# A change to a kernel

A Trainium2 kernel in raw Bass. Each change is traced through the code before it is run; then its result is given, and at the end why.

## The inputs

From the reference program:

~~~python
kernel_name = 'mk_seq_postln_d1_jaxref_r8_88bb48'
~~~

The reference program's inputs, by name, type and shape:

~~~text
L0_attn_X: float32 [8, 256, 256]
L0_attn_ln_g: float32 [256]
L0_attn_ln_b: float32 [256]
L0_attn_Wq: float32 [256, 256]
L0_attn_bq: float32 [256]
L0_attn_Wk: float32 [256, 256]
L0_attn_bk: float32 [256]
L0_attn_Wv: float32 [256, 256]
L0_attn_bv: float32 [256]
L0_attn_Wo: float32 [256, 256]
L0_attn_bo: float32 [256]
L0_ffn_gate_w: float32 [64, 256]
L0_ffn_gate_up_proj: float32 [64, 256, 192]
L0_ffn_down_proj: float32 [64, 96, 256]
L0_ffn_shared_gate_w: float32 [192, 256]
L0_ffn_shared_up_w: float32 [192, 256]
L0_ffn_shared_down_w: float32 [256, 192]
~~~

## The kernel

This version passes the check below. Parts that the changes do not touch are left out, as marked.

~~~python
from contextlib import ExitStack
import numpy as np
import concourse.bass as bass
from concourse import mybir
ALU = mybir.AluOpType
ACT = mybir.ActivationFunctionType
AX = mybir.AxisListType.X
F32 = mybir.dt.float32
BF16 = mybir.dt.bfloat16
U32 = mybir.dt.uint32
P = 128
D = 256
KD = D // P
NB = 8
S = 256
TILES = S // P
NT = NB * TILES
T = NB * S
NH = 16
DH = D // NH
HH = P // DH
E = 64
TOPK = 6
CAP = 64
FI = 96
# ... lines 26 to 29 left out
EPS = 1e-5
Q_SCALE = DH ** -0.5
COPIES = ((0, 3), (3, 2), (5, 1))
STACK = 6 * DH
NEGMAX = 3
# ... lines 35 to 40 left out
ROW = C_DEST + 8
AWAY = 65536.0
CHOOSE_STEPS = 11
# ... lines 44 to 47 left out
def moe_block_kernel(nc, io):
    with ExitStack() as ctx:
        def sb(name, shape, dt=F32):
            return ctx.enter_context(nc.sbuf_tensor(name, shape, dt))
        def sem(name):
            return ctx.enter_context(nc.semaphore(name))
# ... lines 54 to 62 left out
        before = sb("before", [P, P], BF16)
# ... lines 64 to 67 left out
        neg_half = sb("neg_half", [P, TILES])
        own_slot = sb("own_slot", [P, 1])
        wq = sb("wq", [P, KD, D])
        wk = sb("wk", [P, KD, D])
# ... lines 72 to 75 left out
        cols = sb("cols", [P, 8])
# ... lines 77 to 80 left out
        x_all = sb("x_all", [P, NT, D])
        stats1 = sb("stats1", [P, TILES, 6])
        mv1 = sb("mv1", [P, TILES, 2])
        ve1 = sb("ve1", [P, TILES])
        rstd1 = sb("rstd1", [P, TILES])
        xn = sb("xn", [P, TILES, D])
        xnT = sb("xnT", [P, KD, S])
        parts = sb("parts", [P, 4, 3, S], BF16)
        rest = sb("rest", [P, 4, S])
        qs = sb("qs", [STACK + NEGMAX, 2, NH, S], BF16)
        ks = sb("ks", [STACK + NEGMAX, 2, NH, S], BF16)
        vs = sb("vs", [P, 2, TILES, NH, 2 * DH])
        negmax = sb("negmax", [P, TILES, NH])
        negmax_rest = sb("negmax_rest", [P, TILES, NH])
        negmax_part = sb("negmax_part", [P, TILES, 3, NH], BF16)
        negmaxT = sb("negmaxT", [3 * NH, S], BF16)
# ... lines 97 to 105 left out
        row = sb("row", [P, 2, TILES, ROW])
# ... lines 107 to 142 left out
        gxT = z[:].rearrange("p i (k q) -> p i k q", k=KD)
        half_sum = xn[:]
        result = rest[:]
        weights_flat = wgu[:].rearrange("p n e k i -> p (n e k i)")
        routed = weights_flat[:, 0:RRING * TOPK * D].rearrange("p (c j d) -> p c j d", c=RRING, j=TOPK)
        y = weights_flat[:, RRING * TOPK * D:(RRING * TOPK + 4) * D].rearrange("p (c d) -> p c d", c=4)
        psM = [ctx.enter_context(nc.psum_tensor(f"psM{i}", [P, 512], F32)) for i in range(2)]
# ... lines 150 to 155 stand in the diff
        small_in = sem("small_in")
        bias3_in = sem("bias3_in")
        filled = sem("filled")
        x_in = sems("x_in", 3)
        consts = sem("consts")
        pool_step = sem("pool_step")
        setup_v = sem("setup_v")
        route_init = sem("route_init")
        bias_split = sem("bias_split")
        stats1_done = sem("stats1_done")
        mv1_done = sem("mv1_done")
        ve1_done = sem("ve1_done")
        rstd1_done = sem("rstd1_done")
        xn_done = sem("xn_done")
        xT_ps = sem("xT_ps")
        xnT_done = sem("xnT_done")
        qk_ps = sem("qk_ps")
        part1_done = sem("part1_done")
        rest_done = sem("rest_done")
        part2_done = sem("part2_done")
        part3_done = sem("part3_done")
        v_ps = sem("v_ps")
        vs_done = sem("vs_done")
        parts_out = sems("parts_out", 2)
        stack_in = sems("stack_in", 2)
        peak_ps = sem("peak_ps")
        peak_read = sem("peak_read")
        negmax_step = sem("negmax_step")
        negmaxT_ps = sem("negmaxT_ps")
        negmaxT_done = sem("negmaxT_done")
# ... lines 186 to 203 left out
        hraw_done = sem("hraw_done")
# ... lines 205 to 207 left out
        rank_read = sem("rank_read")
# ... lines 209 to 244 left out
        def count(b, per, k):
            it, c = b
            v = per * c + k
            return v if it is None else it * (2 * per) + v
        def count_half(b, per, k):
            it, c = b
            v = per * (c // 2) + k
            return v if it is None else it * per + v
        def wait(eng, s, value):
            if isinstance(value, int) and value <= 0:
                return
            eng.wait_ge(s, value)
        def wait_alone(eng, s, value):
            if isinstance(value, int) and value <= 0:
                return
            eng.wait_ge(s, value)
            if not isinstance(value, int):
                eng.nop(nofuse=True)
        def later(b, n):
            return (b[0], b[1] + n)
        def par(b):
            return b[1] % 2
        def tile_of(b, t):
# ... lines 268 to 274 stand in the diff
                for i in range(2, 4):
                    at(it, i)
            for i in range(NB - 2, NB + 2):
# ... lines 278 to 304 left out
        def nth(p, per, k):
            it, c = p
            v = per * c + k
            return v if it is None else it * (WRING * per) + v
        def nth_slot(p, ring, per, k):
            it, c = p
# ... lines 311 to 314 left out
        def _(sp):
# ... lines 316 to 332 left out
            def stack(b):
                wait_alone(sp, stack_in[par(b)], count_half(b, 16 * 12, 0))
                wait_alone(sp, part3_done, count(b, 2, 2))
                sp.dma_start(parts_d[par(b)].rearrange("m c p t -> p (m c) t"),
                             parts[:].rearrange("p m c t -> p (m c) t")).then_inc(parts_out[par(b)], 16)
                wait_alone(sp, parts_out[par(b)], count_half(b, 16, 16))
                wait_alone(sp, score_ps, count(b, 12, -12))
                src = parts_d[par(b)].rearrange("m c (d h) t -> m (c d) (h t)", h=HH)
                for m in range(2):
                    heads = slice(HH * m, HH * m + HH)
                    for part, (c0, n) in enumerate(COPIES):
                        sp.dma_start(qs[DH * c0:DH * (c0 + n), par(b), heads, :],
                                     src[m, 0:DH * n]).then_inc(stack_in[par(b)], 16)
                        sp.dma_start(ks[DH * c0:DH * (c0 + n), par(b), heads, :],
                                     src[2 + m, DH * part:DH * (part + 1)].unsqueeze(0).broadcast_to(
                                         (n, DH, HH * S))).then_inc(stack_in[par(b)], 16)
            def negmax_rows(b):
                wait_alone(sp, negmaxT_done, count(b, 1, 1))
# ... lines 351 to 357 stand in the diff
                    negmax_rows(m)
            run(sp, step)
            for i in range(2):
                sp.wait_ge(sent[i], 16 * CLEARS + 16 * 6 * TILES * NB // 2)
# ... lines 362 to 398 left out
            for c in range(4):
                sp.wait_ge(out_out[c], 16 * NT // 4)
# ... lines 401 to 406 stand in the diff
            g.memset(upper[:], 0.0).then_inc(pool_step, 1)
            g.memset(neg_half[:], -0.5).then_inc(consts, 1)
# ... lines 409 to 422 left out
                   allow_small_or_imprecise_dtypes=True).then_inc(consts, 1)
            for i in range(2):
# ... lines 425 to 430 stand in the diff
            gu_rows = io["gate_up"].rearrange("(n e) (k p) i -> n p e k i", e=2, p=P)
            dn_rows = io["down"].rearrange("(n e) i d -> n i e d", e=2)
# ... lines 433 to 438 left out
            per_part = T * TOPK // P * D
            for lo in range(0, per_part, 12 * blank):
# ... lines 441 to 451 stand in the diff
                wait(pool, ve2_done, count(b, 1, 1))
                g.tensor_tensor(rstd2[:], ve2[:], neg_half[:], ALU.pow).then_inc(rstd2_done, 1)
            def dispatch(b, t):
                if t == 0:
                    wait_alone(pool, sent[par(b)], count_half(b, 16 * 6 * TILES, 16 * CLEARS))
                    dest = row[:, par(b), :, C_DEST:C_DEST + 8]
                    g.tensor_scalar(dest, dest, float(2 * TOPK * S), None, ALU.add).then_inc(dest_cols, 1)
                    wait_alone(pool, dest_cols, count(b, 1, 1))
                    wait_alone(pool, x1_done, count(b, TILES, TILES))
                    wait_alone(pool, route_step, count(b, ROUTE_STEPS, ROUTE_STEPS))
                for j in range(TOPK):
                    g.indirect_dma_start(
                        out=slots_d, out_offset=bass.IndirectOffsetOnAxis(
# ... lines 465 to 480 stand in the diff
            pool.wait_ge(filled, 16 * fills)
            def scatter(p):
# ... lines 483 to 490 left out
            for n in range(NT):
                i = n % 2
                pool.wait_ge(mv3_done, n + 1)
                g.tensor_scalar(ve3[:, i:i + 1], mv3[:, i, 1:2], EPS, None, ALU.add).then_inc(ve3_done, 1)
                pool.wait_ge(ve3_done, n + 1)
                g.tensor_tensor(rstd3[:, n % 4:n % 4 + 1], ve3[:, i:i + 1], neg_half[:, 0:1], ALU.pow).then_inc(
                    rstd3_done, 1)
        @block.scalar
        def _(act):
            s = nc.scalar
            act.wait_ge(small_in, 32)
            def transpose_out(b):
# ... lines 503 to 530 stand in the diff
                        wait(act, pv_ps, count(b, 4, max(grp - 1, 0)))
                    s.activation(probs[:, grp % 2, 512 * j:512 * (j + 1)], psE[u % 2][:],
                                 ACT.Exp).then_inc(exp_done, 1)
            def negmax_out(b):
                wait(act, negmaxT_ps, count(b, 1, 1))
# ... lines 536 to 542 stand in the diff
                s.copy(x1T[:].rearrange("p k t -> p (k t)"), psG[0][:]).then_inc(x1T_done, 1)
            def gate_out(b):
                for t in range(TILES):
                    wait(act, gate_ps, count(b, 2, t + 1))
                    wait(act, route_step, count(b, ROUTE_STEPS, 0))
                    s.copy(logits[:, t], psG[1 - t][:, 0:E]).then_inc(logits_done, 1)
                    s.copy(hraw[:, bass.ds(tile_of(b, t), 1)].rearrange("p o n -> p (o n)"),
                           psG[1 - t][:, E:E + 2 * SI]).then_inc(hraw_done, 1)
            def keep_x1(b):
                wait(act, x1_done, count(b, TILES, TILES))
                s.copy(x_all[:, bass.ds(tile_of(b, 0), TILES)], row[:, par(b), :, 0:D]).then_inc(x1_kept, 1)
# ... lines 554 to 577 stand in the diff
                wait(act, h_done, count(b, TILES, t - 1))
                s.activation(h_gate[:, t], hraw[:, bass.ds(tile_of(b, t), 1), 0:SI].rearrange("p o n -> p (o n)"),
                             ACT.Silu).then_inc(h_silu, 1)
            def shared_T(b, t):
                wait(act, hT_ps, count(b, TILES, t + 1))
                wait(act, sd_ps, count(b, TILES, t - 1))
                s.copy(hT[:, t].rearrange("p c q -> p (c q)"), psM[t][0:FI, 0:2 * P]).then_inc(hT_done, 1)
            tile_steps(act, shared, shared_T)
            def rows_T(p):
# ... lines 587 to 589 left out
                s.copy(gxT[:, i].rearrange("p k q -> p (k q)"), psG[i][:, 0:D]).then_inc(gT_done, 1)
            def gates(p):
# ... lines 592 to 594 left out
                s.activation(gate[:, i], psO[i][:, 0:FI], ACT.Silu).then_inc(silu_done, 1)
            def outputs_high(p):
# ... lines 597 to 599 left out
                s.activation(eo[CAP:2 * CAP, c], psE[i][CAP:2 * CAP, 0:D], ACT.Copy,
                             scale=gx[CAP:2 * CAP, c, bass.ds(nth(p, 2, C_PROB + 1), 1)]).then_inc(eo_high, 1)
# ... lines 602 to 612 left out
            for n in range(NT):
# ... lines 614 to 616 left out
                s.activation(result[:, n % 4], y[:, n % 4], ACT.Identity, bias=shift3[:, i:i + 1],
                             scale=rstd3[:, n % 4:n % 4 + 1]).then_inc(result_done, 1)
# ... lines 619 to 627 stand in the diff
            v.tensor_scalar(cols[:, 4:6], cols[:, 4:6], Q_SCALE, None, ALU.mult).then_inc(setup_v, 1)
            rest_row = bias_rest[:]
            v.tensor_copy(bias_part[:, 0], bias_row[:]).then_inc(bias_split, 1)
            dve.wait_ge(bias_split, 1)
            v.tensor_tensor(rest_row, bias_row[:], bias_part[:, 0], ALU.subtract).then_inc(bias_split, 1)
# ... lines 633 to 635 left out
            v.tensor_tensor(rest_row, rest_row, bias_part[:, 1], ALU.subtract).then_inc(bias_split, 1)
            dve.wait_ge(bias_split, 4)
            v.tensor_copy(bias_part[:, 2], rest_row).then_inc(bias_split, 1)
            dve.wait_ge(consts, 10)
# ... lines 640 to 682 stand in the diff
                wait(dve, negmaxT_ps, count(b, 1, 0))
                v.tensor_copy(negmax_part[:, :, 0], negmax[:]).then_inc(negmax_step, 1)
                wait(dve, negmax_step, count(b, 4, 1))
                v.tensor_tensor(negmax_rest[:], negmax[:], negmax_part[:, :, 0], ALU.subtract).then_inc(
# ... lines 687 to 690 left out
                v.tensor_tensor(negmax_part[:, :, 2], negmax_rest[:], negmax_part[:, :, 1],
                                ALU.subtract).then_inc(negmax_step, 1)
            SUM_ROWS = [DH + i % DH for i in range(2 * DH)]
            def normalise(b, grp):
                if grp == 0:
                    wait_alone(dve, wo_ps, count(b, 1, 0))
                wait_alone(dve, pv_ps, count(b, 4, grp + 1))
                v.stream_shuffle(rowsum[:], psO[grp % 2][:, 0:S], SUM_ROWS).then_inc(rowsum_done, 1)
                wait(dve, rowsum_done, count(b, 4, grp + 1))
                v.reciprocal(rinv[:], rowsum[:]).then_inc(rinv_done, 1)
                wait(dve, rinv_done, count(b, 4, grp + 1))
                v.tensor_tensor(oT[:, grp], psO[grp % 2][:, 0:S], rinv[:], ALU.mult).then_inc(oT_done, 1)
            def norm_mid(b):
                wait(dve, wo_ps, count(b, 1, 1))
                v.tensor_tensor(z[:], psG[0][:].rearrange("p (t d) -> p t d", t=TILES), x_tiles(b),
                                ALU.add).then_inc(z_done, 1)
                wait(dve, z_done, count(b, 1, 1))
                for t in range(TILES):
                    v.bn_stats(stats2[:, t], z[:, t]).then_inc(stats2_done, 1)
                wait_alone(dve, stats2_done, count(b, TILES, TILES))
                for t in range(TILES):
                    v.bn_aggr(mv2[:, t], stats2[:, t]).then_inc(mv2_done, 1)
            def norm_mid_end(b):
                wait(dve, rstd2_done, count(b, 1, 1))
                wait(dve, sent[par(b)], count_half(b, 16 * 6 * TILES, 16 * CLEARS))
                wait(dve, x1_kept, count(b, 1, -1))
                for t in range(TILES):
                    v.tensor_scalar(row[:, par(b), t, 0:D], z[:, t], mv2[:, t, 0:1], rstd2[:, t:t + 1],
                                    ALU.subtract, ALU.mult).then_inc(x1_done, 1)
            def route_signals(b, done):
                def chained(ins):
                    done[0] += 1
                    ins.then_inc(route_step, 1)
                    wait_alone(dve, route_step, count(b, ROUTE_STEPS, done[0]))
                def loose(ins):
                    done[0] += 1
                    ins.then_inc(route_step, 1)
                return chained, loose
            def choose(b):
                r = row[:, par(b)]
                chained, loose = route_signals(b, [0])
# ... lines 732 to 737 left out
                chained(v.reciprocal(linv[:], lsum[:]))
                chained(v.tensor_tensor(r[:, :, C_PROB:C_PROB + E], lexp[:],
                                        linv[:].unsqueeze(2).broadcast_to((P, TILES, E)), ALU.mult))
                loose(v.max(top8[:, 0], r[:, 0, C_PROB:C_SENT + SENT]))
                chained(v.max(top8[:, 1], r[:, 1, C_PROB:C_SENT + SENT]))
                loose(v.match_replace(left[:, 0], top8[:, 0], r[:, 0, C_PROB:C_SENT + SENT], -1.0))
# ... lines 744 to 756 stand in the diff
                loose(v.max(r[:, 0, C_SLOT:C_SLOT + 8], slot[:, 0]))
                chained(v.max(r[:, 1, C_SLOT:C_SLOT + 8], slot[:, 1]))
# ... lines 759 to 790 stand in the diff
            dve.wait_ge(x1_kept, NB)
            def shared(b, t):
                wait(dve, h_silu, count(b, TILES, t + 1))
                wait(dve, hT_ps, count(b, TILES, t - 1))
                v.tensor_tensor(h[:, t], h_gate[:, t],
                                hraw[:, bass.ds(tile_of(b, t), 1), SI:2 * SI].rearrange("p o n -> p (o n)"),
                                ALU.mult).then_inc(h_done, 1)
            def shared_out(b, t):
                wait(dve, sd_ps, count(b, TILES, t + 1))
                v.tensor_tensor(x_tiles(b, t), psE[t][:, 0:D], x_tiles(b, t), ALU.add).then_inc(sh_done, 1)
            tile_steps(dve, shared, shared_out)
            def destinations(p):
                c = p[1] % GRING
                wait_alone(dve, slots_in[c], nth_slot(p, GRING, 16, 16))
                v.tensor_scalar(own_slot[:], own_slot[:], float(P), None, ALU.add).then_inc(dest_step, 1)
# ... lines 806 to 847 left out
            for n in range(NT):
# ... lines 849 to 854 left out
                v.tensor_tensor(y[:, n % 4], psE[i][:, 0:D], half_sum[:, i], ALU.add).then_inc(y_done, 1)
                dve.wait_ge(y_done, n + 1)
                v.bn_stats(stats3[:, i], y[:, n % 4]).then_inc(stats3_done, 1)
                dve.wait_ge(stats3_done, n + 1)
                v.bn_aggr(mv3[:, i], stats3[:, i]).then_inc(mv3_done, 1)
# ... lines 860 to 863 left out
        def _(pe):
            mm = nc.tensor.matmul
# ... lines 866 to 911 stand in the diff
                               ks[0:STACK, i, 4 * u + j, 0:P], start=j == 0, stop=False, skip_group_check=True)
                        out, mask = bank[:].rearrange("p (h k) -> p h k", h=4), (P, 4, P)
                    else:
                        for j in range(2):
                            mm(bank[:, j * S:(j + 1) * S], qs[0:STACK, i, 2 * (u - 4) + j, P:S],
                               ks[0:STACK, i, 2 * (u - 4) + j, :], start=j == 0, stop=False,
                               skip_group_check=True)
# ... lines 919 to 932 stand in the diff
                i = par(b)
                grp, j = divmod(u, 3)
                if u == 0:
                    wait(pe, negmax_in[i], count_half(b, 48, 48))
                wait(pe, exp_done, count(b, 12, max(u - 1, 0)))
                for n in range(2 if j < 2 else 4):
                    h_, width, q0 = (4 * grp + 2 * j + n, S, 0) if j < 2 else (4 * grp + n, P, P)
                    keys = slice(0, P) if j < 2 else slice(P, S)
                    mm(psE[u % 2][:, n * width:(n + 1) * width], ks[:, i, h_, keys], qs[:, i, h_, q0:S],
                       start=n == 0, stop=False, skip_group_check=True)
                out = psE[u % 2][:].rearrange("p (h q) -> p h q", h=2 if j < 2 else 4)[:, :, 0:P]
                mm(out, ident_bf[:], lower[:].unsqueeze(1).broadcast_to((P, 2 if j < 2 else 4, P)), start=False,
                   stop=True, skip_group_check=True).then_inc(score_ps, 1)
            def weighted(b, grp):
# ... lines 947 to 952 stand in the diff
                    mm(bank[32 * j:32 * j + 32, 0:S], vs[:, i, 0, 4 * grp + j], probs[:, grp % 2, j * S:(j + 1) * S],
                       start=True, stop=False, skip_group_check=True)
                for j in range(4):
                    ins = mm(bank[32 * j:32 * j + 32, P:S], vs[:, i, 1, 4 * grp + j],
# ... lines 957 to 971 stand in the diff
                ins = mm(out, ones_bf[0:3, :], bias3[:, 1], start=False, stop=True)
                if t == TILES - 1:
                    ins.then_inc(wo_ps, 1)
            def x1_T(b):
                wait(pe, x1_done, count(b, TILES, TILES))
                for k in range(KD):
                    for t in range(TILES):
                        ins = nc.tensor.transpose(psG[0][:, k * S + t * P:k * S + (t + 1) * P],
                                                  row[:, par(b), t, k * P:(k + 1) * P], ident[:])
                ins.then_inc(x1T_ps, 1)
            def gate_project(b, f, r):
                wait(pe, x1T_done, count(b, 1, 1))
                if f:
                    wait(pe, vs_done, count(f, 1, 1))
                elif r:
                    wait(pe, rank_read, count(r, 1, 2))
                for t in range(TILES):
                    for k in range(KD):
# ... lines 990 to 1041 stand in the diff
            def shared_T(b, t):
                wait(pe, h_done, count(b, TILES, t + 1))
                wait(pe, hT_done, count(b, TILES, t - 1))
                for c in range(2):
                    ins = nc.tensor.transpose(psM[t][0:FI, c * P:(c + 1) * P], h[:, t, c * FI:(c + 1) * FI],
                                              ident[:])
                ins.then_inc(hT_ps, 1)
            def shared_down(b, t):
                wait(pe, hT_done, count(b, TILES, t + 1))
                wait(pe, sh_done, count(b, TILES, t - 1))
                for c in range(2):
                    ins = mm(psE[t][:, 0:D], hT[:, t, c], wsd[:, c], start=c == 0, stop=c == 1)
                ins.then_inc(sd_ps, 1)
# ... lines 1055 to 1061 left out
            def rows_T(p):
# ... lines 1063 to 1065 left out
                for k in range(KD):
                    ins = nc.tensor.transpose(psG[i][:, k * P:(k + 1) * P], gx[:, c, k * P:(k + 1) * P], ident[:])
                ins.then_inc(gT_ps, 1)
            def gate_up(p):
# ... lines 1070 to 1073 left out
                for k in range(KD):
                    for e in range(2):
                        ins = mm(psO[i][CAP * e:CAP * (e + 1), 0:2 * FI], gxT[:, i, k, CAP * e:CAP * (e + 1)],
# ... lines 1077 to 1083 left out
            def down(p):
# ... lines 1085 to 1088 left out
                for e in range(2):
                    ins = mm(psE[i][CAP * e:CAP * (e + 1), 0:D], hidT[:, i, CAP * e:CAP * (e + 1)], wdn[:, c, e],
# ... lines 1091 to 1104 left out
            for n in range(NT):
# ... lines 1106 to 1112 left out
                for j in range(3):
                    ins = mm(psE[i][:, 0:D], ident[:], routed[:, c, j], start=False, stop=j == 2)
# ... lines 1115 to 1145 left out
~~~

## The check

Each version is built for the chip and then run in the instruction-level simulator with its race detector on. The run must end, and the outputs must be finite and agree with the reference within bounds. A version can fail by a data race, a semaphore race, a deadlock, NaN or inf, wrong values, a read of memory that it has not written, or a refusal by the build. The simulator fills memory that was never written with NaN and refuses most reads of bytes that still belong to an earlier tile. The race detector takes semaphore waits and drains, with what follows from them, as order. Queue order serves between TensorE's matmuls and transposes, except in the row-tile case below; on another engine it does not order a compute instruction's write after an earlier compute instruction's read, whatever the distance. It also counts as data races, when nothing orders them, two engines on one PSUM bank and 32-partition quadrant, reads included; two matmuls from different row tiles of one tiling mode into one bank and quadrant; and two Pool instructions in which different Q7 cores both read or both write the same 16 partitions, the cores being counted from each operand's start partition. A wait on an engine's compute instruction covers its earlier compute instructions. Most reads of SBUF or PSUM bytes last written under another tensor's name are refused, padding included.

## Change 1, to the kernel above

~~~diff
--- before.py
+++ after.py
@@ -150,6 +150,8 @@
         psE = [ctx.enter_context(nc.psum_tensor(f"psE{i}", [P, 512], F32)) for i in range(2)]
         psO = [ctx.enter_context(nc.psum_tensor(f"psO{i}", [P, 512], F32)) for i in range(2)]
         psG = [ctx.enter_context(nc.psum_tensor(f"psG{i}", [P, 512], F32)) for i in range(2)]
+        qk_bank = [psG[1], psO[0]]
+        peak_bank = [psM[0], psM[1], psE[0], psE[1]]
         wq_in = sem("wq_in")
         wkv_in = sem("wkv_in")
         weights_in = sem("weights_in")
@@ -268,7 +270,7 @@
             return count(b, TILES, t)
         def run(eng, step):
             def at(it, i):
-                step(*[(it, b) if 0 <= b < NB else None for b in (i + 1, i, i - 1, i - 2, i + 2)])
+                step(*[(it, b) if 0 <= b < NB else None for b in (i + 1, i, i - 1, i - 2)])
             for i in range(-1, 2):
                 at(None, i)
             with eng.Fori(0, 2) as it:
@@ -351,7 +353,7 @@
                 for c in range(3):
                     sp.dma_start(qs[STACK + c:STACK + c + 1, par(b)],
                                  negmaxT[NH * c:NH * (c + 1), :]).then_inc(negmax_in[par(b)], 16)
-            def step(f, m, a, r, n):
+            def step(f, m, a, r):
                 if f:
                     stack(f)
                 if m:
@@ -401,6 +403,11 @@
         @block.gpsimd
         def _(pool):
             g = nc.gpsimd
+            def power_in(b):
+                wait_alone(pool, mv1_done, count(b, TILES, TILES))
+                g.tensor_scalar(ve1[:], mv1[:, :, 1], EPS, None, ALU.add).then_inc(ve1_done, 1)
+                wait(pool, ve1_done, count(b, 1, 1))
+                g.tensor_tensor(rstd1[:], ve1[:], neg_half[:], ALU.pow).then_inc(rstd1_done, 1)
             g.memset(zeros[:], 0.0).then_inc(pool_step, 1)
             g.memset(ident[:], 0.0).then_inc(pool_step, 1)
             g.memset(before[:], 1.0).then_inc(pool_step, 1)
@@ -425,6 +432,7 @@
                 g.iota(row[:, i, :, C_DEST:C_DEST + 8], [[TOPK * P, TILES], [1, 8]],
                        base=1 + (i - 2) * TOPK * S, channel_multiplier=TOPK,
                        allow_small_or_imprecise_dtypes=True).then_inc(consts, 1)
+            power_in((None, 0))
             flat = slots_d.rearrange("(p n) r -> p (n r)", p=P)
             for i in range(NSLOT // P // 4):
                 pool.dma_start(flat[:, i * 4 * ROW:(i + 1) * 4 * ROW], zeros[:]).then_inc(sent[i % 2], 16)
@@ -441,11 +449,6 @@
                 pool.dma_start(flat[:, lo:lo + 12 * blank].rearrange("p (n w) -> p n w", w=blank),
                                zeros[:, 0:blank].unsqueeze(1).broadcast_to((P, 12, blank))).then_inc(filled, 16)
             fills = per_part // (12 * blank)
-            def power_in(b):
-                wait_alone(pool, mv1_done, count(b, TILES, TILES))
-                g.tensor_scalar(ve1[:], mv1[:, :, 1], EPS, None, ALU.add).then_inc(ve1_done, 1)
-                wait(pool, ve1_done, count(b, 1, 1))
-                g.tensor_tensor(rstd1[:], ve1[:], neg_half[:], ALU.pow).then_inc(rstd1_done, 1)
             def power_mid(b):
                 wait_alone(pool, mv2_done, count(b, TILES, TILES))
                 g.tensor_scalar(ve2[:], mv2[:, :, 1], EPS, None, ALU.add).then_inc(ve2_done, 1)
@@ -465,16 +468,14 @@
                             ap=slot_idx[:, par(b), t, j:j + 1], axis=0),
                         in_=row[:, par(b), t, :], in_offset=None, bounds_check=NSLOT - 1,
                         oob_is_err=False).then_inc(sent[par(b)], 16)
-            def step(f, m, a, r, n):
+            def step(f, m, a, r):
+                if f and (f[0] is not None or f[1] > 0):
+                    power_in(f)
+                if a:
+                    power_mid(a)
                 if r:
                     dispatch(r, 0)
-                if a:
-                    power_mid(a)
-                if r:
                     dispatch(r, 1)
-                if n:
-                    power_in(n)
-            power_in((None, 0))
             for i in range(2):
                 pool.wait_ge(sent[i], 16 * CLEARS)
             run(pool, step)
@@ -503,28 +504,29 @@
                 wait(act, xT_ps, count(b, 1, 1))
                 wait(act, v_ps, count(b, 1, 0))
                 for k in range(KD):
-                    s.activation(xnT[:, k], psG[0][:, k * S:(k + 1) * S], ACT.Identity,
+                    s.activation(xnT[:, k], psM[0][:, k * S:(k + 1) * S], ACT.Identity,
                                  bias=cols[:, 2 + k:3 + k], scale=cols[:, k:k + 1]).then_inc(xnT_done, 1)
-            def split_qk(b):
-                if b[0] is None and b[1] == 0:
-                    act.wait_ge(setup_v, 4)
-                before_b = later(b, -1)
-                if before_b[0] is not None or before_b[1] >= 0:
-                    wait(act, parts_out[par(before_b)], count_half(before_b, 16, 16))
-                for i in range(2):
-                    wait(act, qk_ps, count(b, 2, i + 1))
-                    for m in range(2):
-                        s.activation(parts[:, 2 * i + m, 0], psG[1 - i][:, m * S:(m + 1) * S], ACT.Identity,
-                                     bias=cols[:, 4 + 2 * i + m:5 + 2 * i + m]).then_inc(part1_done, 1)
-                    wait(act, rest_done, count(b, 4, 2 * i + 2))
-                    s.copy(parts[:, 2 * i:2 * i + 2, 1], rest[:, 2 * i:2 * i + 2]).then_inc(part2_done, 1)
+            def part1(b, i):
+                if i == 0:
+                    if b[0] is None and b[1] == 0:
+                        act.wait_ge(setup_v, 3)
+                    before_b = later(b, -1)
+                    if before_b[0] is not None or before_b[1] >= 0:
+                        wait(act, parts_out[par(before_b)], count_half(before_b, 16, 16))
+                wait(act, qk_ps, count(b, 2, i + 1))
+                for m in range(2):
+                    s.activation(parts[:, 2 * i + m, 0], qk_bank[i][:, m * S:(m + 1) * S], ACT.Identity,
+                                 bias=cols[:, 4 + 2 * i + m:5 + 2 * i + m]).then_inc(part1_done, 1)
+            def part2(b, i):
+                wait(act, rest_done, count(b, 4, 2 * i + 2))
+                s.copy(parts[:, 2 * i:2 * i + 2, 1], rest[:, 2 * i:2 * i + 2]).then_inc(part2_done, 1)
             def values(b):
                 wait(act, v_ps, count(b, 1, 1))
                 wait(act, pv_ps, count(b, 4, -4))
                 s.copy(vs[:, par(b), :, :, 0:DH],
                        psG[1][:].rearrange("p (t h d) -> p t h d", t=TILES, h=NH)).then_inc(vs_done, 1)
-            def exponents(b):
-                for u in range(12):
+            def exponents(b, lo, hi):
+                for u in range(lo, hi):
                     grp, j = divmod(u, 3)
                     wait(act, score_ps, count(b, 12, u + 1))
                     if j == 0:
@@ -536,7 +538,7 @@
                 prev = later(b, -1)
                 if prev[0] is not None or prev[1] >= 0:
                     wait(act, negmax_in[par(prev)], count_half(prev, 48, 48))
-                s.copy(negmaxT[:], psG[1][0:3 * NH, 0:S // 2].bitcast(BF16)).then_inc(negmaxT_done, 1)
+                s.copy(negmaxT[:], psO[1][0:3 * NH, 0:S // 2].bitcast(BF16)).then_inc(negmaxT_done, 1)
             def x1T_out(b):
                 wait(act, x1T_ps, count(b, 1, 1))
                 wait(act, gate_ps, count(b, 2, 0))
@@ -554,24 +556,30 @@
             def router_exp(b):
                 wait(act, route_step, count(b, ROUTE_STEPS, 2))
                 s.activation(lexp[:], lexp[:], ACT.Exp).then_inc(lexp_done, 1)
-            def step(f, m, a, r, n):
+            def step(f, m, a, r):
+                if r:
+                    router_exp(r)
+                if a:
+                    exponents(a, 0, 8)
                 if f:
                     transpose_out(f)
                 if r:
-                    router_exp(r)
+                    keep_x1(r)
+                if a:
+                    exponents(a, 8, 12)
                 if f:
-                    split_qk(f)
-                if a:
-                    exponents(a)
+                    part1(f, 0)
+                    part1(f, 1)
+                    part2(f, 0)
+                if a:
+                    x1T_out(a)
                 if f:
+                    part2(f, 1)
                     values(f)
-                if a:
-                    x1T_out(a)
-                    gate_out(a)
                 if m:
                     negmax_out(m)
                 if a:
-                    keep_x1(a)
+                    gate_out(a)
             run(act, step)
             act.wait_ge(hraw_done, NT)
             def shared(b, t):
@@ -619,9 +627,20 @@
         @block.vector
         def _(dve):
             v = nc.vector
+            def x_tiles(b, t=None):
+                if t is None:
+                    return x_all[:, bass.ds(tile_of(b, 0), TILES)]
+                return x_all[:, bass.ds(tile_of(b, t), 1)].rearrange("p o d -> p (o d)")
+            def stats_in(b):
+                wait(dve, x_in[min(b[1], 2)], 16)
+                for t in range(TILES):
+                    v.bn_stats(stats1[:, t], x_tiles(b, t)).then_inc(stats1_done, 1)
+                wait_alone(dve, stats1_done, count(b, TILES, TILES))
+                for t in range(TILES):
+                    v.bn_aggr(mv1[:, t], stats1[:, t]).then_inc(mv1_done, 1)
+            stats_in((None, 0))
             v.memset(wo[:], 0.0).then_inc(setup_v, 1)
             v.memset(vs[:], 1.0).then_inc(setup_v, 1)
-            v.memset(ks[STACK:STACK + NEGMAX], 1.0).then_inc(setup_v, 1)
             v.memset(earlier[:], 0.0).then_inc(route_init, 1)
             v.memset(row[:, :, :, C_SENT:C_SENT + SENT], 2.0).then_inc(rank_read, 1)
             dve.wait_ge(small_in, 32)
@@ -640,43 +659,31 @@
             v.tensor_copy(ident_bf[:], ident[:]).then_inc(setup_v, 1)
             dve.wait_ge(wq_in, 16)
             v.tensor_scalar(wq[:], wq[:], Q_SCALE, None, ALU.mult).then_inc(setup_v, 1)
-            def x_tiles(b, t=None):
-                if t is None:
-                    return x_all[:, bass.ds(tile_of(b, 0), TILES)]
-                return x_all[:, bass.ds(tile_of(b, t), 1)].rearrange("p o d -> p (o d)")
-            def stats_in(b):
-                wait(dve, x_in[min(b[1], 2)], 16)
-                for t in range(TILES):
-                    v.bn_stats(stats1[:, t], x_tiles(b, t)).then_inc(stats1_done, 1)
-                wait_alone(dve, stats1_done, count(b, TILES, TILES))
-                for t in range(TILES):
-                    v.bn_aggr(mv1[:, t], stats1[:, t]).then_inc(mv1_done, 1)
             def norm_in(b):
                 wait(dve, rstd1_done, count(b, 1, 1))
                 wait(dve, xT_ps, count(b, 1, 0))
                 for t in range(TILES):
                     v.tensor_scalar(xn[:, t], x_tiles(b, t), mv1[:, t, 0:1], rstd1[:, t:t + 1],
                                     ALU.subtract, ALU.mult).then_inc(xn_done, 1)
-            def split_qk(b):
-                for i in range(2):
-                    for m in range(2):
-                        mm = 2 * i + m
-                        wait(dve, part1_done, count(b, 4, 2 * i + 2))
-                        v.scalar_tensor_tensor(rest[:, mm], psG[1 - i][:, m * S:(m + 1) * S],
-                                               cols[:, 4 + mm:5 + mm], parts[:, mm, 0], ALU.add,
-                                               ALU.subtract).then_inc(rest_done, 1)
-                    wait(dve, part2_done, count(b, 2, i + 1))
-                    two = slice(2 * i, 2 * i + 2)
-                    v.tensor_tensor(parts[:, two, 2], rest[:, two], parts[:, two, 1],
-                                    ALU.subtract).then_inc(part3_done, 1)
+            def rest_of(b, i):
+                for m in range(2):
+                    mm = 2 * i + m
+                    wait(dve, part1_done, count(b, 4, 2 * i + 2))
+                    v.scalar_tensor_tensor(rest[:, mm], qk_bank[i][:, m * S:(m + 1) * S],
+                                           cols[:, 4 + mm:5 + mm], parts[:, mm, 0], ALU.add,
+                                           ALU.subtract).then_inc(rest_done, 1)
+            def part3(b, i):
+                wait(dve, part2_done, count(b, 2, i + 1))
+                two = slice(2 * i, 2 * i + 2)
+                v.tensor_tensor(parts[:, two, 2], rest[:, two], parts[:, two, 1], ALU.subtract).then_inc(part3_done, 1)
             def maxima(b, lo, hi):
                 for u in range(lo, hi):
                     wait(dve, peak_ps, count(b, 12, u + 1))
                     if u < 4:
-                        out, src = negmax[:, 0, 4 * u:4 * u + 4], psM[u % 2][:].rearrange("p (h k) -> p h k", h=4)
+                        out, src = negmax[:, 0, 4 * u:4 * u + 4], peak_bank[u % 4][:].rearrange("p (h k) -> p h k", h=4)
                     else:
                         w = u - 4
-                        out, src = negmax[:, 1, 2 * w:2 * w + 2], psM[u % 2][:].rearrange("p (h k) -> p h k", h=2)
+                        out, src = negmax[:, 1, 2 * w:2 * w + 2], peak_bank[u % 4][:].rearrange("p (h k) -> p h k", h=2)
                     v.tensor_reduce(out, src, AX, ALU.max, negate=True).then_inc(peak_read, 1)
             def negmax_split(b):
                 wait(dve, peak_read, count(b, 12, 12))
@@ -744,13 +751,15 @@
                 chained(v.match_replace(left[:, 1], top8[:, 1], r[:, 1, C_PROB:C_SENT + SENT], -1.0))
                 chained(v.tensor_scalar(chosen[:], left[:, :, 0:E], 0.0, None, ALU.is_lt))
                 loose(v.tensor_tensor(earlier[:, 1], earlier[:, 0], chosen[:, 0], ALU.add))
-            def place(b):
-                r = row[:, par(b)]
-                chained, loose = route_signals(b, [CHOOSE_STEPS])
+            def read_ranks(b):
+                _, loose = route_signals(b, [CHOOSE_STEPS])
                 wait(dve, rank_ps, count(b, 1, 1))
                 rank = psG[1][:, 0:TILES * E].rearrange("p (t e) -> p t e", t=TILES)
                 loose(v.scalar_tensor_tensor(kept[:], rank, float(CAP), chosen[:], ALU.is_lt, ALU.mult))
                 v.tensor_tensor(slot[:], rank, slot_base[:], ALU.add).then_inc(rank_read, 1)
+            def place(b):
+                r = row[:, par(b)]
+                chained, loose = route_signals(b, [CHOOSE_STEPS + 1])
                 wait_alone(dve, rank_read, count(b, 1, 2))
                 loose(v.tensor_tensor(earlier[:, 0], earlier[:, 1], chosen[:, 1], ALU.add))
                 chained(v.tensor_tensor(slot[:], slot[:], kept[:], ALU.mult))
@@ -759,32 +768,44 @@
                 chained(v.tensor_scalar(away[:], r[:, :, C_SLOT:C_SLOT + 8], 0.0, AWAY, ALU.is_equal, ALU.mult))
                 loose(v.scalar_tensor_tensor(slot_idx[:, par(b)], r[:, :, C_SLOT:C_SLOT + 8], -1.0, away[:],
                                              ALU.add, ALU.add))
-            def step(f, m, a, r, n):
+            def step(f, m, a, r):
                 if f:
+                    if f[0] is not None or f[1] > 0:
+                        stats_in(f)
                     norm_in(f)
+                if f and f[0] is None and f[1] == 0:
+                    v.memset(ks[STACK:STACK + NEGMAX], 1.0).then_inc(setup_v, 1)
                 if r:
                     choose(r)
+                if a:
+                    for grp in range(3):
+                        normalise(a, grp)
+                if r:
+                    read_ranks(r)
+                if a:
+                    normalise(a, 3)
+                if m:
+                    maxima(m, 0, 4)
+                if a:
+                    norm_mid(a)
+                if m:
+                    maxima(m, 4, 6)
                 if f:
-                    split_qk(f)
+                    rest_of(f, 0)
                 if r:
                     place(r)
                 if a:
-                    for grp in range(4):
-                        normalise(a, grp)
-                if m:
-                    maxima(m, 0, 6)
-                if a:
-                    norm_mid(a)
+                    norm_mid_end(a)
                 if m:
                     maxima(m, 6, 9)
-                if a:
-                    norm_mid_end(a)
+                if f:
+                    part3(f, 0)
+                    rest_of(f, 1)
                 if m:
                     maxima(m, 9, 12)
                     negmax_split(m)
-                if n:
-                    stats_in(n)
-            stats_in((None, 0))
+                if f:
+                    part3(f, 1)
             dve.wait_ge(route_init, 1)
             dve.wait_ge(rank_read, 1)
             run(dve, step)
@@ -866,46 +887,50 @@
             pe.wait_ge(consts, 10)
             def transpose_in(b):
                 wait(pe, xn_done, count(b, TILES, TILES))
-                wait(pe, rest_done, count(b, 4, 0))
-                wait(pe, hraw_done, count(b, TILES, -2 * TILES))
+                wait(pe, peak_read, count(b, 12, -12))
                 for k in range(KD):
                     for t in range(TILES):
-                        ins = nc.tensor.transpose(psG[0][:, k * S + t * P:k * S + (t + 1) * P],
+                        ins = nc.tensor.transpose(psM[0][:, k * S + t * P:k * S + (t + 1) * P],
                                                   xn[:, t, k * P:(k + 1) * P], ident[:])
                 ins.then_inc(xT_ps, 1)
-            def project(b):
-                if b[0] is None and b[1] == 0:
-                    pe.wait_ge(setup_v, 6)
-                    pe.wait_ge(wkv_in, 32)
-                    pe.wait_ge(bias3_in, 48)
-                wait(pe, xnT_done, count(b, KD, KD))
-                for i, (w, bank) in enumerate(((wq, psG[1]), (wk, psG[0]))):
-                    if i == 0:
-                        wait(pe, negmaxT_done, count(b, 1, -1))
-                        if b[0] is None and b[1] == 1:
-                            pe.wait_ge(vs_done, 1)
-                    for m in range(2):
-                        for k in range(KD):
-                            ins = mm(bank[:, m * S:(m + 1) * S], w[:, k, m * P:(m + 1) * P], xnT[:, k],
-                                     start=k == 0, stop=k == KD - 1)
-                    ins.then_inc(qk_ps, 1)
-            def values(b, r):
+            def project(b, i, a, r):
+                if i == 0:
+                    if b[0] is None and b[1] == 0:
+                        pe.wait_ge(setup_v, 5)
+                        pe.wait_ge(wkv_in, 32)
+                        pe.wait_ge(bias3_in, 48)
+                    wait(pe, xnT_done, count(b, KD, KD))
+                    if r:
+                        wait(pe, rank_read, count(r, 1, 2))
+                    else:
+                        wait(pe, vs_done, count(b, 1, 0))
+                elif not a:
+                    wait(pe, rest_done, count(b, 4, 0))
+                w, bank = (wq, wk)[i], qk_bank[i]
+                for m in range(2):
+                    for k in range(KD):
+                        ins = mm(bank[:, m * S:(m + 1) * S], w[:, k, m * P:(m + 1) * P], xnT[:, k],
+                                 start=k == 0, stop=k == KD - 1)
+                ins.then_inc(qk_ps, 1)
+            def values(b):
                 wait(pe, rest_done, count(b, 4, 2))
-                if r:
-                    wait(pe, rank_read, count(r, 1, 2))
                 for t in range(TILES):
                     for k in range(KD):
                         mm(psG[1][:, t * D:(t + 1) * D], xnT[:, k, t * P:(t + 1) * P], wv[:, k],
                            start=k == 0, stop=False)
                     ins = mm(psG[1][:, t * D:(t + 1) * D], ones_bf[0:3, :], bias3[:, 0], start=False, stop=True)
                 ins.then_inc(v_ps, 1)
-            def peak(b, lo, hi):
+            def peak(b, lo, hi, f=None):
                 i = par(b)
                 if lo == 0:
                     wait(pe, stack_in[i], count_half(b, 16 * 12, 16 * 12))
+                    if b[0] is None and b[1] == 0:
+                        pe.wait_ge(setup_v, 6)
+                    if f:
+                        wait(pe, xnT_done, count(f, KD, KD))
                 for u in range(lo, hi):
-                    wait(pe, peak_read, count(b, 12, u - 1))
-                    bank = psM[u % 2]
+                    wait(pe, peak_read, count(b, 12, max(u - 3, 0)))
+                    bank = peak_bank[u % 4]
                     if u < 4:
                         for j in range(4):
                             mm(bank[:, j * P:(j + 1) * P], qs[0:STACK, i, 4 * u + j, 0:P],
@@ -919,14 +944,12 @@
                         out, mask = bank[:].rearrange("p (h k) -> p h k", h=2)[:, :, P:S], (P, 2, P)
                     mm(out, ident_bf[:], upper[:].unsqueeze(1).broadcast_to(mask), start=False, stop=True,
                        skip_group_check=True).then_inc(peak_ps, 1)
-            def negmax_T(b, a, f):
+            def negmax_T(b, a):
                 wait_alone(pe, negmax_step, count(b, 4, 4))
-                if a:
-                    wait_alone(pe, hraw_done, count(a, TILES, 1))
-                elif f:
-                    wait_alone(pe, vs_done, count(f, 1, 1))
+                if not a:
+                    wait(pe, negmaxT_done, count(b, 1, 0))
                 for t in range(TILES):
-                    ins = nc.tensor.transpose(psG[1][0:3 * NH, t * P // 2:(t + 1) * P // 2].bitcast(BF16),
+                    ins = nc.tensor.transpose(psO[1][0:3 * NH, t * P // 2:(t + 1) * P // 2].bitcast(BF16),
                                               negmax_part[:, t].rearrange("p c h -> p (c h)"), ident_bf[:])
                 ins.then_inc(negmaxT_ps, 1)
             def scores(b, u):
@@ -947,6 +970,8 @@
                 i, bank = par(b), psO[grp % 2]
                 if grp == 0:
                     wait(pe, vs_done, count(b, 1, 1))
+                    if b[0] is not None or b[1] + 2 <= NB:
+                        wait(pe, rest_done, count(b, 4, 8))
                 wait(pe, exp_done, count(b, 12, 3 * grp + 3))
                 wait(pe, oT_done, count(b, 4, max(grp - 1, 0)))
                 for j in range(4):
@@ -957,15 +982,12 @@
                              probs[:, grp % 2, 1024 + j * P:1024 + (j + 1) * P], start=False, stop=True,
                              skip_group_check=True)
                 ins.then_inc(pv_ps, 1)
-            def out_project(b, f, t):
+            def out_project(b, t):
                 if t == 0:
                     if b[0] is None and b[1] == 0:
                         pe.wait_ge(weights_in, 16 * 6)
                     wait(pe, oT_done, count(b, 4, 4))
-                    if f:
-                        wait(pe, rest_done, count(f, 4, 4))
-                    else:
-                        wait(pe, hraw_done, count(b, TILES, 0))
+                    wait(pe, hraw_done, count(b, TILES, 0))
                 out = psG[0][:, t * D:(t + 1) * D]
                 for grp in range(4):
                     mm(out, oT[:, grp, t * P:(t + 1) * P], wo[:, grp], start=grp == 0, stop=False)
@@ -990,52 +1012,52 @@
                         ins = mm(psG[1 - t][:, 0:E + 2 * SI], x1T[:, k, t * P:(t + 1) * P], wgate[:, k],
                                  start=k == 0, stop=k == KD - 1)
                     ins.then_inc(gate_ps, 1)
-            def rank(b, f):
+            def rank(b):
                 wait(pe, route_step, count(b, ROUTE_STEPS, CHOOSE_STEPS))
-                if f:
-                    wait(pe, rest_done, count(f, 4, 2))
-                else:
-                    wait(pe, negmaxT_done, min(b[1] + 2, NB))
-                    wait(pe, hraw_done, count(b, TILES, 1))
+                wait(pe, hraw_done, count(b, TILES, 1))
                 out = psG[1][:, 0:TILES * E]
                 mm(out, before[:], chosen[:].rearrange("p t e -> p (t e)"), start=True, stop=False)
                 mm(out, ones_bf[:], earlier[:].rearrange("p t e -> p (t e)"), start=False,
                    stop=True).then_inc(rank_ps, 1)
-            def step(f, m, a, r, n):
-                if f:
-                    transpose_in(f)
-                    project(f)
-                if a:
-                    scores(a, 0)
-                    scores(a, 1)
-                if r:
-                    rank(r, f)
-                if a:
-                    for u in range(2, 12):
+            def step(f, m, a, r):
+                if a:
+                    for u in range(12):
                         scores(a, u)
                         if u in (4, 7, 10):
                             weighted(a, (u - 4) // 3)
+                        if u == 4 and f:
+                            transpose_in(f)
+                        if u == 7 and r:
+                            rank(r)
                     weighted(a, 3)
+                else:
+                    if f:
+                        transpose_in(f)
+                    if r:
+                        rank(r)
+                if m:
+                    peak(m, 0, 4, f)
+                if a:
+                    out_project(a, 0)
+                    out_project(a, 1)
                 if f:
-                    values(f, r)
-                if m:
-                    peak(m, 0, 4)
-                if a:
-                    out_project(a, f, 0)
+                    project(f, 0, a, r)
                 if m:
                     peak(m, 4, 6)
-                if a:
-                    out_project(a, f, 1)
+                if f:
+                    project(f, 1, a, r)
                 if m:
                     peak(m, 6, 9)
                 if a:
                     x1_T(a)
                 if m:
                     peak(m, 9, 12)
+                if f:
+                    values(f)
+                if m:
+                    negmax_T(m, a)
                 if a:
                     gate_project(a, f, r)
-                if m:
-                    negmax_T(m, a, f)
             run(pe, step)
             pe.wait_ge(peak_read, 12 * NB)
             pe.wait_ge(exp_done, 12 * NB)
~~~

### Trace

1. The diff, in order.
- `qk_bank = [psG[1], psO[0]]` and `peak_bank = [psM[0], psM[1], psE[0], psE[1]]` rename PSUM owners.
- `run` drops the i+2 argument, so f=i+1, m=i, a=i-1, r=i-2.
- Pool: `power_in` moves up, block 0 before the clears; the step order changes.
- ACT: the transpose source becomes psM0, `split_qk` becomes part1/part2, `exponents` is split 0-8 and 8-12, `negmaxT` comes from psO1, and `keep_x1` moves to r.
- DVE: `stats_in((None, 0))` moves first, the ks memset moves after `norm_in(0)`, rest_of/part3/read_ranks are split out, and the order is new.
- PE: new waits and interleaving; `setup_v` thresholds change.

2. Setup counts. The `setup_v` increments now run wo=1, vs=2, cols=3, ident_bf=4, wq=5, ks=6, all on DVE in FIFO order. ACT `act.wait_ge(setup_v, 3)` covers cols and vs. PE `setup_v, 5` covers wq, and `peak` of block 0 waits for 6. Does anything read ks rows 96..98 earlier? Peak reads only `ks[0:STACK`; scores come a step later. Closed by the 6.

3. Early `power_in((None, 0))`. Pool waits for mv1_done>=2. DVE issues `stats_in` first, needing only x_in[0], so there is no cycle with `consts`, whose increments all precede it on Pool. The load of x is in left-out lines. neg_half is read by pow after `wait(pool, ve1_done, 1)`, and that wait on a later Pool instruction covers the neg_half memset. Closed.

4. Stats for f inside step f. Could `bn_aggr` of f overwrite mv1 while `norm_in(f-1)` still reads it on DVE? `wait_alone(dve, stats1_done, ...)` waits on bn_stats issued after that norm_in, so it covers it. The write of rstd1 follows mv1_done(f), also later than norm_in(f-1). ve1 and stats1 are ordered through rstd1_done(f-1). For loop blocks 3 and 4, `x_in[min(b[1],2)]` is x_in[2].

5. psM0. `transpose_in(f)` waits for peak_read 12f-12 = 12m, so every maximum of m-1 is read. For f=1 the value is 0, and the earlier reader is transpose_out(0), covered by project(0,0) waiting for xnT_done=2. Peak(m) then waits for `xnT_done, count(f, KD, KD)`, so ACT has left psM0. With f absent there is no transpose.

6. Peak with four banks. `max(u - 3, 0)`: u=4 waits for 1 read, u=8 for 5, u=11 for 8; each frees bank u-4. psE was read by exponents of a; weighted(a,3) waited for exp_done 12a+12. In the next step scores u=0 waits for negmax_in, which follows the split, hence all maxima. Closed.

7. psO0. project(f,1) needs normalise(a,2) finished: out_project waited for oT_done 4a+4. Without a (i=0, f=1) it waits for rest_done 4. Then weighted(a,0) must follow rest_of(f-1,1): `rest_done, count(b, 4, 8)` is 4(a+2)=4f, all blocks through f-1, part1 included since rest waits for part1_done. For a=7 the guard `b[1] + 2 <= NB` skips it, and a=6 already waited for 32. The loop form carries the same numbers plus 8 per trip.

8. psO1. negmax_T(m) follows normalise(a,3) by oT_done. weighted(a,1) follows negmax_out(a) since negmax_in(a) comes from a DMA that waited for negmaxT_done. At i=0 nothing has used psO1.

9. psG1, in PE order rank(r), project(f,0), values(f), gate t=0. Rank waits for hraw_done 2r+1, the t=0 read, which covers the logits copy. Project waits for rank_read r+2 (the sentinel memset gives the first 1), which is slot's read, after kept's. Without r: i=0 waits for vs_done 1, i=1 for 2. values waits for rest_done 4f+2; gate waits for vs_done f+1, or for rank_read at i=7 and 8. Every reader is covered.

10. psG0: out_project waits for hraw_done 2a, x1_T for x1_done (after the z read), gate t=1 for x1T_done. The removed rest_done wait goes with f's departure from psG0.

11. Is there a cycle? Take i=2 (f=3, m=2, a=1, r=0).
- Pool power_in(3) needs only stats, so norm_in(3) runs; router_exp(0) is first on ACT, so choose(0) finishes before the normalises.
- PE u=4: weighted 0, then transposes. ACT does exps 0..7, then transpose_out, keep_x1(0) (x1_done is from the earlier step), exps 8..11.
- PE u=9 wants exp count 8, already given; u=10 wants 9, after transpose_out. Exponent u=9 wants pv 2, given at u=7.
- Rank at u=7 needs choose. weighted 2 needs one oT, weighted 3 two, and read_ranks sits between normalise 2 and 3; the rank is already issued.

12. Second half. DVE maxima 0-4, norm_mid (wo_ps after peak 0-4), maxima 4-6 (peak u=5 needs 2 reads), rest_of(3,0), place, norm_mid_end (Pool runs power_mid before dispatch). PE x1_T then proceeds. part3(3,0) needs part2, issued after part1(3,1), whose project(3,1) precedes peak 6. part2(3,1) after x1T_out needs rest_of(3,1) and x1_T, neither of which needs ACT further. negmax_T, negmax_out, gate_out follow. The SP stack waits for part3_done, met at the step's end. No cycle appears.

13. Same-engine overwrites. Is rest rewritten by rest_of(f,0) before part3(f-1,1) read it? part1(f) waited for parts_out(f-1), whose DMA waited for part3_done. xnT waits for v_ps f, and values is the last reader. place starts at CHOOSE_STEPS+1 since read_ranks took one step, so ROUTE_STEPS still sums. kept's read follows `wait_alone(dve, rank_read, ...)`, a later instruction than its write. earlier[:,0] is rewritten after rank_ps, so PE has read it. x1_kept>=a-1 covers row parity a.

14. Operands: the bitcast psO1 view is 48 partitions by 128 fp32 columns, inside one bank; all banks are [P,512]. The tail waits for peak_read 96 and exp_done 96, so psE is free for the shared phase.

15. Weighing: no unordered pair and no cycle shows. The riskiest access is project(f,1) in psO0, shared with weighted; `wait(pe, rest_done, count(b, 4, 8))` and out_project's oT_done wait close it. The residual risk is the left-out load lines. The forecast is a pass.

Verdict before the run: it passes the check (chance of passing: 86 in 100).

### Result

The version passed the check.

## Why change 1 passed

A near version deadlocked:

~~~text
DeadlockException: Deadlock detected!
simulate(): machine quiescent with 24 timeline(s) still parked — deadlock:
  Core 0: PE waits for DVE, DVE waits for PE.
  The program has branches, so an instruction said to be still to come may never run.
  Core 0: PE is stuck at I-4785 (Matmult, kernel.py:906): rank_read (Sem160) is 1 and must be >= 2. DVE I-2681 (TensorTensor, kernel.py:760) would add 1, but comes 7 instructions after I-2668, where DVE is stuck; 5 more instructions would add to it.
  Core 0: DVE is stuck at I-2668 (TensorReduce, kernel.py:687): peak_ps (Sem132) is 28 and must be >= 29. PE I-4748 (Matmult, kernel.py:939) adds 1 on each pass of its loo
~~~

From that version to this one:

~~~diff
--- before.py
+++ after.py
@@ -752,11 +752,13 @@
                 chained(v.tensor_scalar(chosen[:], left[:, :, 0:E], 0.0, None, ALU.is_lt))
                 loose(v.tensor_tensor(earlier[:, 1], earlier[:, 0], chosen[:, 0], ALU.add))
-            def place(b):
-                r = row[:, par(b)]
-                chained, loose = route_signals(b, [CHOOSE_STEPS])
+            def read_ranks(b):
+                _, loose = route_signals(b, [CHOOSE_STEPS])
                 wait(dve, rank_ps, count(b, 1, 1))
                 rank = psG[1][:, 0:TILES * E].rearrange("p (t e) -> p t e", t=TILES)
                 loose(v.scalar_tensor_tensor(kept[:], rank, float(CAP), chosen[:], ALU.is_lt, ALU.mult))
                 v.tensor_tensor(slot[:], rank, slot_base[:], ALU.add).then_inc(rank_read, 1)
+            def place(b):
+                r = row[:, par(b)]
+                chained, loose = route_signals(b, [CHOOSE_STEPS + 1])
                 wait_alone(dve, rank_read, count(b, 1, 2))
                 loose(v.tensor_tensor(earlier[:, 0], earlier[:, 1], chosen[:, 1], ALU.add))
@@ -777,6 +779,10 @@
                     choose(r)
                 if a:
-                    for grp in range(4):
+                    for grp in range(3):
                         normalise(a, grp)
+                if r:
+                    read_ranks(r)
+                if a:
+                    normalise(a, 3)
                 if m:
                     maxima(m, 0, 4)
~~~

The easiest place to break was the loop between PE and DVE over psG1. In `step`, PE issues `project(f, 0, a, r)` before `peak(m, 4, 6)`, and that project waits `wait(pe, rank_read, count(r, 1, 2))`. DVE must therefore give that increment before it blocks in `maxima(m, 4, 6)`. The call `read_ranks(r)`, placed between `normalise` 2 and 3, does so. Its own need, `rank_ps`, is met by `rank(r)` at u == 7, before either block.

In the near version the rank reads and the `rank_read` increment still sat in `place(r)`, after both `maxima(m, 4, 6)` and `rest_of(f, 0)`. The message fits f=3, m=2, a=1, r=0. `rank_read` is 1, from the sentinel memset, and 0+2=2 is wanted. `peak_ps` is 28 and 24+5=29 is wanted, which is u=4 of the maxima. The missing add, I-2681, comes 7 instructions after I-2668, where DVE is stuck. The peak that would add to `peak_ps` stands behind the stuck project.

The rule comes from the code and the message: each engine takes its stream in order, so an increment placed behind a wait that depends on it never comes.

On a chip. No chip run of this version is shown, and a pass in the simulator leaves that open.

The trace in hindsight. The forecast was right. Steps 9 and 11 decided it: step 9 gives project's wait as `rank_read` r+2, and step 11 places `read_ranks` between normalise 2 and 3 with the rank already issued. The cycle walk in step 12 does not join the two: it never says that `project(3, 0)`, and so peak u=4, hangs on that increment, the very edge on which the near version stopped. Recounted: rest_done 4a+8 is 4f, peak u=11 waits for 8 reads, and the `setup_v` order ends at 6 with the ks memset. The load of x in step 3 rested on left-out lines, a doubt that the pass settles for the simulator.

To carry over. When instructions are reordered across engines, list for each wait the increment it needs and every wait ahead of that increment on its own engine. Here a PSUM bank's release had to come before the DVE waits on matmuls queued behind the bank's next user.
